# A change to a kernel

A Trainium2 kernel in raw Bass. Each change is traced through the code before it is run; then its result is given, and at the end why.

## The inputs

The reference program's inputs, by name, type and shape:

~~~text
L0_attn_hidden_states: float32 [1, 1024, 512]
L0_attn_Wq: float32 [4096, 512]
L0_attn_bq: float32 [4096]
L0_attn_Wk: float32 [1024, 512]
L0_attn_bk: float32 [1024]
L0_attn_Wv: float32 [1024, 512]
L0_attn_bv: float32 [1024]
L0_attn_Wo: float32 [512, 4096]
L0_attn_M: float32 [8, 128, 128]
L0_attn_z: float32 [8, 128]
L0_ffn_ln_w: float32 [512]
L0_ffn_gate_w: float32 [1792, 512]
L0_ffn_up_w: float32 [1792, 512]
L0_ffn_down_w: float32 [512, 1792]
L1_attn_Wqkv: float32 [512, 544]
L1_attn_Wo: float32 [512, 512]
L1_ffn_base_W: float32 [512, 512]
L1_ffn_gate_W: float32 [28, 512]
L1_ffn_lora_A: float32 [28, 8, 512]
L1_ffn_lora_B: float32 [28, 512, 8]
~~~

## The kernel

This version passes the check below. Parts that the changes do not touch are left out, as marked.

~~~python
from contextlib import ExitStack
import numpy as np
import concourse.bass as bass
from concourse import mybir
F32 = mybir.dt.float32
F32R = mybir.dt.float32r
BF16 = mybir.dt.bfloat16
U32 = mybir.dt.uint32
ALU = mybir.AluOpType
ACT = mybir.ActivationFunctionType
X = mybir.AxisListType.X
P = 128
S = 1024
HID = 512
NT = S // P
KC = HID // P
BANK = 512
LN_EPS = 1e-5
H0, D0, G0 = 8, 128, 4
DEN_EPS = 1e-6
INNER = 1792
NJ = INNER // P
RMS_EPS = 1e-5
HALF = 4
WCH = 2 * KC * P + HID
# ... lines 26 to 33 stand in the diff
STK = 64
BIAS_ROWS = 6
QHI, QLO = BIAS_ROWS, BIAS_ROWS + 2 * D1
VW = 32
# ... lines 38 to 40 left out
NE, RANK, SCALING = 28, 8, 2.0
# ... lines 42 to 44 left out
def split12(v):
    v = np.asarray(v, np.float32)
    hi = ((v.view(np.uint32) + np.uint32(0x800)) & np.uint32(0xFFFFF000)).view(np.float32)
    return hi, (v - hi).astype(np.float32)
def constants():
    slopes = ((2.0 ** (-(2.0 ** -2.0))) ** np.arange(1, H1 + 1, dtype=np.float64)).astype(np.float32)
    s_hi, s_lo = split12(slopes)
    pos = np.arange(S, dtype=np.float32)
# ... lines 53 to 55 left out
    one = np.ones((S, 1), np.float32)
    q_bias = np.stack([one * s_hi, a_hi, a_lo, one * s_lo, b_hi, b_lo], -1)
    q_bias = q_bias.reshape(NT, P, H1 * BIAS_ROWS).transpose(1, 0, 2)
    k_bias = np.stack([pos, one[:, 0], one[:, 0], pos, one[:, 0], one[:, 0]], -1)
    k_bias = k_bias.reshape(NT, P, BIAS_ROWS).transpose(1, 0, 2)
    w0 = w0.reshape(NT, P, PAIRS, 2).transpose(1, 0, 3, 2)
    c = np.arange(P)
    later = np.where(c[None, :] > c[:, None], np.float32(-1e30), np.float32(0))
    masks = np.stack([np.eye(P, dtype=np.float32), later, later.T])
    return {
        "c_ident": np.eye(P, dtype=np.float32),
        "c_masks": masks.transpose(1, 0, 2),
# ... lines 68 to 70 left out
        "c_iota": np.tile(np.arange(NE, dtype=np.float32), (P, 1)),
# ... lines 72 to 117 left out
    for last in left:
        slots[start[NT - 1] - LEAD][3][0].append(last)
    enter, busy, at = [], set(), 0
    for t in range(NT):
        at = max(at, (t + 1) * (t + 2) - 1 + 2)
# ... lines 123 to 129 left out
        at = max(enter[t] + 8, start[NT - 1])
        while at in busy:
# ... lines 132 to 148 left out
        for step, after, place in steps:
            slots[enter[t] + after][4][place].append((t, step))
        for step, after, place in steps3:
# ... lines 152 to 158 left out
def build(nc, A, out):
    ctx = ExitStack()
    with ctx:
        def sb(name, shape, dt=F32):
            return ctx.enter_context(nc.sbuf_tensor(name, shape, dt))
        def sem(name):
            return ctx.enter_context(nc.semaphore(name))
        def sems(name, n):
            return [sem(f"{name}{i}") for i in range(n)]
# ... lines 168 to 172 left out
        lnw = sb("lnw", [P, HID])
        ident = sb("ident", [P, P])
        masks = sb("masks", [P, 3, P], BF16)
# ... lines 176 to 183 left out
        den = sb("den", [P, NT, 3, H0])
# ... lines 185 to 196 left out
        b_at = nc.sbuf_base
        c_at = b_at + 32 * kib + 512
        room = 158 * kib + 512
        sb("arena", [P, room // 4])
        def at(name, start, kb, shape, dt=F32):
            size = int(np.prod(shape[1:])) * mybir.dt.size(dt)
            assert start + int(kb * kib) + size <= b_at + room, (name, start + kb * kib + size - b_at - room)
            return nc.alloc_sbuf_tensor_at(name, shape, dt, offset=start + int(kb * kib))
        mt_hi = at("mt_hi", b_at, 0, [P, KC, S], F32R)
        mt_lo = at("mt_lo", b_at, 16, [P, KC, S], F32R)
        we_hi = at("we_hi", b_at, 0, [P, KC, HID + LG], F32R)
        we_lo = at("we_lo", b_at, 12, [P, KC, HID + LG], F32R)
        lb_hi = at("lb_hi", b_at, 24, [ER // 2, 2, HID], F32R)
# ... lines 210 to 216 stand in the diff
        q0 = at("q0", c_at, 66, [P, H0 * D0])
        e0 = at("e0", c_at, 70, [P, H0 * D0])
        sig = at("sig", c_at, 74, [P, 2, H0 * D0])
        prod = at("prod", c_at, 82, [P, H0 * D0])
        sigt_hi = at("sigt_hi", c_at, 86, [P, H0, P], F32R)
        sigt_lo = at("sigt_lo", c_at, 90, [P, H0, P], F32R)
# ... lines 223 to 228 stand in the diff
        wf_raw = at("wf_raw", c_at, 36, [P, RAW_BUFS, WCH])
        silu = at("silu", c_at, 58, [P, 2, HALF * P])
        hid = at("hid", c_at, 62, [P, 2, HALF * P])
        hid_hi = at("hid_hi", c_at, 66, [P, 2, HALF * P], F32R)
        hid_lo = at("hid_lo", c_at, 70, [P, 2, HALF * P], F32R)
        wkv_raw = at("wkv_raw", c_at, 80, [P, KC, HID + 2 * D1])
        wkv_hi = at("wkv_hi", c_at, 89, [P, KC, HID + 2 * D1], F32R)
        wkv_lo = at("wkv_lo", c_at, 97.5, [P, KC, HID + 2 * D1], F32R)
# ... lines 237 to 250 left out
        ht_lo = at("ht_lo", c_at, 106, [ER // 2, 2, 2, P], F32R)
        attn = nx[:, 1, 0, :]
        at_hi, at_lo = nt_hi[:, 0], nt_lo[:, 0]
        delta3 = at("delta3", c_at, 110, [P, 2, HID])
# ... lines 255 to 260 stand in the diff
        S2 = [psum[:, b, :] for b in (0, 1, 6)]
        S2_LAST = [psum[:, b, :] for b in (6, 0, 1, 2, 3)]
        PV, BG = psum[:, 5, :], psum[:, 4, :]
# ... lines 264 to 271 stand in the diff
        we_in = sems("we_in", 2)
        pre_var, pre_rstd, nx_ready, tr_done, nt_hi_ready, nt_ready = (
            sems(n, PHASES) for n in ("pre_var", "pre_rstd", "nx_ready", "tr_done", "nt_hi_ready", "nt_ready"))
# ... lines 275 to 284 stand in the diff
        wf_hi_ready, wf_ready, g_done, u_done, silu_ready, hid_f_ready, hid_hi_ready, hid_ready, down_done = map(
            sem, ("wf_hi_ready", "wf_ready", "g_done", "u_done", "silu_ready", "hid_f_ready", "hid_hi_ready",
                  "hid_ready", "down_done"))
        wkv_hi_ready, wkv_ready, wo1_hi_ready, wo1_ready = map(
            sem, ("wkv_hi_ready", "wkv_ready", "wo1_hi_ready", "wo1_ready"))
        qkv_done, q_hi_ready, k_hi_ready, v_ready, qs_ready, ks_ready, pads_ready, qs_bias = map(
            sem, ("qkv_done", "q_hi_ready", "k_hi_ready", "v_ready", "qs_ready", "ks_ready", "pads_ready", "qs_bias"))
        ktr_done, kt_ready, qtr_done, qt_act, qt_dve = map(sem, ("ktr_done", "kt_ready", "qtr_done", "qt_act", "qt_dve"))
        s1_done, s1_read, shift_ready, shift_t_ready = map(sem, ("s1_done", "s1_read", "shift_ready", "shift_t_ready"))
        shift_in = sems("shift_in", 2)
        s2_done, p_ready, pv_done, o_read = map(sem, ("s2_done", "p_ready", "pv_done", "o_read"))
        bg_o, bg_o_read, bg_a, at_hi_ready, bg_a_read = map(sem, ("bg_o", "bg_o_read", "bg_a", "at_hi_ready", "bg_a_read"))
        we_hi_ready, we_ready, lb_hi_ready, lb_ready = map(sem, ("we_hi_ready", "we_ready", "lb_hi_ready", "lb_ready"))
        l3_done, gap_ready, gap_exp, hs_ready, ht_done, ht_hi_ready, ht_ready = map(
            sem, ("l3_done", "gap_ready", "gap_exp", "hs_ready", "ht_done", "ht_hi_ready", "ht_ready"))
        out_sem = sem("out_sem")
# ... lines 301 to 309 left out
        early += [[] for t in range(NT + 1 - len(early))]
        early = [[items[len(items) * i // 3:len(items) * (i + 1) // 3] for i in range(3)] for items in early]
        last_use = 4 * batch_base[NT - 1]
        def s1_bank(use):
# ... lines 314 to 319 stand in the diff
            if p in (1, 2):
                return mt_hi[:, :, cols(t)], mt_lo[:, :, cols(t)]
            if p == 3:
                return qt[:, 0:KC, cols(t)], qt[:, KC:2 * KC, cols(t)]
# ... lines 324 to 326 left out
                return nx[:, 1, t % 2, :]
            return (delta3 if p == 3 else delta)[:, t % 2, :]
        def f32(ap):
            return ap.bitcast(F32)
# ... lines 331 to 354 stand in the diff
            for c in range(2 * NJ):
                if c == 0:
                    sp.wait_ge(mw_ready, H0)
                if c >= RAW_BUFS:
                    sp.wait_ge(wf_ready, c - RAW_BUFS + 1)
                sp.dma_start(wf_raw[:, c % RAW_BUFS, :], A["wf"][c % NJ]).then_inc(wf_in[c % RAW_BUFS], 16)
                if c == 4:
                    sp.wait_ge(y_done[0], NT)
                    sp.dma_start(wkv_raw[:], A["wkv"]).then_inc(wkv_in, 16)
                    sp.dma_start(qbias[:].rearrange("p t h b -> p t (h b)"), A["c_qbias"]).then_inc(tab_in, 16)
            for t in range(NT):
                sp.wait_ge(shift_t_ready, t + 1)
                for p in range(2):
                    for part in range(2):
                        row = STK * p + BIAS_ROWS - 2 + part
                        src = (2 * p + part) * PAIRS
                        sp.dma_start(f32(qt[row:row + 1, :, cols(t)]), f32(shift_t[src:src + PAIRS, t % 2, :]))\
                          .then_inc(shift_in[t % 2], 16)
                if t == 1:
                    sp.wait_ge(qs_bias, 2 * NT)
                    sp.wait_ge(ktr_done, NT)
                    sp.dma_start(wo1_raw[:], A["wo1"]).then_inc(wo1_in, 16)
                if t == 2:
                    sp.wait_ge(wo1_ready, 1)
                    for k in range(2):
                        sp.dma_start(we_raw[:, k, :], A["we"][k]).then_inc(we_in[k], 16)
                if t == 4:
                    sp.wait_ge(we_ready, 2)
                    for k in range(2):
                        sp.dma_start(we_raw[:, k, :], A["we"][k + 2]).then_inc(we_in[k], 16)
                    sp.dma_start(lb_raw[:], A["lb"][:, 0, :]).then_inc(lb_in, 16)
                if t == NT - 1:
                    sp.wait_ge(lb_ready, 1)
                    sp.dma_start(lb_raw[:], A["lb"][:, 1, :]).then_inc(lb_in, 16)
            for t in range(NT):
                sp.wait_ge(x_ready[3], t + 1)
                sp.dma_start(out[0, cols(t), :], x[:, t, :]).then_inc(out_sem, 16)
            sp.wait_ge(out_sem, 16 * NT)
        @block.vector
        def _(dve):
            steps = [0]
            def link(ins):
                steps[0] += 1
                ins.then_inc(dve_step, 1)
                dve.wait_ge(dve_step, steps[0])
            def stats(kind, i, src, ready):
                link(dve.bn_stats(bn[:, kind, i, :], src))
                link(dve.bn_aggr(mv[:, kind, i, :], bn[:, kind, i, :]))
                v = mv[:, kind, i, 1:2]
                if kind == 0 and i // NT == 1:
                    ins = dve.tensor_scalar(ve[:, kind, i:i + 1], v, 1.0 + RMS_EPS, LN_EPS * RMS_EPS, ALU.mult, ALU.add)
                else:
                    ins = dve.tensor_scalar(ve[:, kind, i:i + 1], v, LN_EPS, None, ALU.add)
                ins.then_inc(ready, 1)
            def pre_stats(p, t):
                if p == 0:
                    dve.wait_ge(x_in[t], 16)
# ... lines 412 to 414 left out
            def pre_norm(p, t):
                i = p * NT + t
                dve.wait_ge(pre_rstd[p], t + 1)
                if t >= 2:
                    dve.wait_ge(tr_done[p], t - 1)
                dve.tensor_scalar(nx[:, int(p == 1), t % 2, :], x[:, t, :], mv[:, 0, i, 0:1], rstd[:, 0, i:i + 1],
                                  ALU.subtract, ALU.mult).then_inc(nx_unscaled if p == 1 else nx_ready[p], 1)
            def pre_lo(p, t):
                hi, lo = tile_transpose(p, t)
                dve.wait_ge(nt_hi_ready[p], t + 1)
                dve.tensor_tensor(lo, TR[p].rearrange("p (k n) -> p k n", k=KC), f32(hi), ALU.subtract)\
                   .then_inc(nt_ready[p], 1)
# ... lines 427 to 443 stand in the diff
                dve.tensor_tensor(q0[:], Q0.rearrange("p a n -> p (a n)"), bq_b[:], ALU.add).then_inc(q0_ready, 1)
            def sigma(t):
                dve.wait_ge(q0_exp, t + 1)
# ... lines 447 to 449 left out
                dve.scalar_tensor_tensor(sig[:, t % 2, :], e0[:], 1.0, q0[:], ALU.min, ALU.add).then_inc(sig_ready, 1)
            def denominator(t):
                dve.wait_ge(prod_ready, t + 1)
                link(dve.tensor_reduce(den[:, t, 0, :], prod[:].rearrange("p (h d) -> p h d", h=H0), X, ALU.add))
                link(dve.tensor_scalar(den[:, t, 1, :], den[:, t, 0, :], DEN_EPS, None, ALU.add))
                dve.reciprocal(den[:, t, 2, :], den[:, t, 1, :]).then_inc(den_ready, 1)
            def sig_low(t):
                dve.wait_ge(sigt_hi_ready, t + 1)
                dve.tensor_tensor(sigt_lo[:], SIGT.rearrange("p a (h n) -> p (a h) n", h=H0 // 2), f32(sigt_hi[:]),
                                  ALU.subtract).then_inc(sigt_ready, 1)
            def hidden(c):
# ... lines 461 to 464 left out
                dve.tensor_tensor(hid[:, c % 2, :], silu[:, c % 2, :], UP, ALU.mult).then_inc(hid_f_ready, 1)
            def hidden_low(c):
                dve.wait_ge(hid_hi_ready, c + 1)
                dve.tensor_tensor(hid_lo[:, c % 2, :], hid[:, c % 2, :], f32(hid_hi[:, c % 2, :]), ALU.subtract)\
                   .then_inc(hid_ready, 1)
# ... lines 470 to 480 stand in the diff
                    hidden(0)
                if 3 <= i:
                    pre_stats(1, i - 3)
                if i + 2 < NT:
                    pre_stats(0, i + 2)
# ... lines 486 to 503 stand in the diff
                if 3 <= i:
                    pre_lo(1, i - 3)
                if i + 2 < NT:
# ... lines 507 to 514 left out
            for c in range(1, 2 * NJ):
# ... lines 516 to 519 left out
                if 0 <= turned + 1 < HALF:
                    pre_norm(2, turned + 1)
# ... lines 522 to 524 left out
                if c == 2:
                    pre_norm(1, NT - 1)
# ... lines 527 to 535 left out
            def q_low(t):
                dve.wait_ge(q_hi_ready, t + 1)
                s = qs[:, t % 2, :, :]
                dve.scalar_tensor_tensor(s[:, :, QLO:QLO + D1], QP[t % 2].rearrange("p (h d) -> p h d", d=D1), SCALE,
                                         f32(s[:, :, QHI:QHI + D1]), ALU.mult, ALU.subtract).then_inc(qs_ready, 1)
            def k_low(t):
                dve.wait_ge(k_hi_ready, t + 1)
                for r in range(2):
                    ins = dve.tensor_tensor(ks[:, t % 2, r, QHI + D1:QLO], KVP[:, 0:D1],
                                            f32(ks[:, t % 2, r, QHI:QHI + D1]), ALU.subtract)
                    ins.then_inc(ks_ready, 1)
            def q_turned(t, g):
                dve.wait_ge(qtr_done, 4 * t + g + 1)
                dve.tensor_copy(qt[:, 4 * g:4 * g + 4, cols(t)],
                                STKT[g % 2].rearrange("p (j n) -> p j n", j=4)).then_inc(qt_dve, 1)
            def row_maxima(t, n):
                b = t % 2
                use = s1_use[t, n]
                if n < len(pieces[t]):
# ... lines 555 to 568 left out
                    link(dve.tensor_tensor(wshift[:, b, 1, :], w0[:, t, :], m, ALU.subtract))
                    w = wshift[:, b, 1, :]
                    link(dve.tensor_copy(shift[:, b, :, 0, :].bitcast(F32R), w))
                    dve.tensor_tensor(shift[:, b, :, 1, :], w, shift[:, b, :, 0, :], ALU.subtract)\
# ... lines 573 to 595 left out
            def back(t, step):
# ... lines 597 to 613 left out
                elif step == "norm3":
                    pre_norm(3, t)
                elif step == "low3":
                    pre_lo(3, t)
            def gates(t):
# ... lines 619 to 622 left out
                dve.tensor_tensor(prob[:, t, 0:1], top[:, t, 1:2], top[:, t, 0:1], ALU.subtract).then_inc(gap_ready, 1)
# ... lines 624 to 627 left out
                link(dve.tensor_scalar(pr[:, 2:3], pr[:, 1:2], 1.0, None, ALU.add))
# ... lines 629 to 633 left out
                link(dve.tensor_tensor(gate[:, t % 2, 2, :], gate[:, t % 2, 0, :], gate[:, t % 2, 1, :], ALU.add))
                if t >= 2:
                    dve.wait_ge(ht_done, t - 1)
                dve.tensor_tensor(hs[:, t % 2, :].rearrange("p (e r) -> p e r", e=NE),
                                  L3[t % 2][:, NE:LG].rearrange("p (e r) -> p e r", e=NE),
                                  gate[:, t % 2, 2, :].unsqueeze(2).broadcast_to([P, NE, RANK]), ALU.mult)\
                   .then_inc(hs_ready, 1)
            def h_low(t):
                dve.wait_ge(ht_hi_ready, t + 1)
                dve.tensor_tensor(ht_lo[:, t % 2], HT[0:ER // 2, :].rearrange("p (c n) -> p c n", c=2),
                                  f32(ht_hi[:, t % 2]), ALU.subtract).then_inc(ht_ready, 1)
# ... lines 645 to 665 left out
        def _(act):
            def split_hi(dst, src, sem_, scale=1.0):
                act.activation(dst, src, ACT.Copy, scale=scale).then_inc(sem_, 1)
            def pre_hi(p, t):
# ... lines 670 to 673 left out
                split_hi(hi, TR[p].rearrange("p (k n) -> p k n", k=KC), nt_hi_ready[p])
            def post_apply(p, t, y):
                i = p * NT + t
                act.wait_ge(post_rstd[p], t + 1)
                if p == 1:
                    if t >= HALF:
                        act.wait_ge(x_ready[p], t - HALF + 1)
                elif t >= 2:
# ... lines 682 to 693 stand in the diff
                if t:
                    act.wait_ge(y_done[0], t)
                split_hi(sigt_hi[:], SIGT.rearrange("p a (h n) -> p (a h) n", h=H0 // 2), sigt_hi_ready)
            def weight_hi(c):
                act.wait_ge(wf_in[c % RAW_BUFS], 16 * (c // RAW_BUFS + 1))
                if c >= WBUFS:
                    act.wait_ge(down_done, c - WBUFS + 1)
                elif c == 0:
                    act.wait_ge(q0_done, NT)
                split_hi(wf_hi[:, c % WBUFS, :], wf_raw[:, c % RAW_BUFS, :], wf_hi_ready)
            def gate_silu(c):
                act.wait_ge(g_done, c + 1)
                if c >= 2:
                    act.wait_ge(hid_f_ready, c - 1)
                act.activation(silu[:, c % 2, :], GATE, ACT.Silu).then_inc(silu_ready, 1)
            for i in range(NT + 2):
                first, last = (HEADS_AT[i], HEADS_AT[i + 1]) if i < 3 else (0, 0)
                if 1 <= i <= NT:
                    act.wait_ge(den_ready, i)
                    for h in range(H0):
                        w = slice(h * D0, (h + 1) * D0)
                        s = sig[:, (i - 1) % 2, w]
                        ins = act.activation(s, s, ACT.Copy, scale=den[:, i - 1, 2, h:h + 1])
# ... lines 717 to 732 stand in the diff
                if i == NT + 1:
                    gate_silu(0)
                if 3 <= i:
                    pre_hi(1, i - 3)
# ... lines 737 to 740 left out
                if 2 <= i:
                    post_apply(0, i - 2, Y0[i % 2])
                if i == NT:
                    weight_hi(1)
# ... lines 745 to 758 stand in the diff
                    act.wait_ge(wkv_in, 16)
                    split_hi(wkv_hi[:, c - 8], wkv_raw[:, c - 8], wkv_hi_ready)
                if c == NJ:
                    for t in range(HALF):
# ... lines 763 to 765 left out
            for t in range(NT + 1):
                if t >= 1:
                    u = t - 1
                    act.wait_ge(ktr_done, u + 1)
                    for p in range(2):
                        r = slice(STK * p, STK * (p + 1))
                        act.activation(kt[r, p, cols(u)], TR[2][r, 0:P], ACT.Copy).then_inc(kt_ready, 1)
                    for g in (0, 2):
                        act.wait_ge(qtr_done, 4 * u + g + 1)
                        act.activation(qt[:, 4 * g:4 * g + 4, cols(u)],
                                       STKT[g % 2].rearrange("p (j n) -> p j n", j=4), ACT.Copy).then_inc(qt_act, 1)
                if 2 <= t <= HALF + 1:
                    pre_hi(2, t + HALF - 2)
                if t < NT:
                    act.wait_ge(qkv_done, t + 1)
                    if t == 0:
                        act.wait_ge(pads_ready, 4)
                    if t >= 2:
# ... lines 784 to 791 stand in the diff
                    if t >= 2:
                        act.wait_ge(qtr_done, 4 * (t - 1))
                    q = QP[t % 2].rearrange("p (h d) -> p h d", d=D1)
                    act.activation(s[:, :, QHI:QHI + 2 * D1].rearrange("p h (r d) -> p h r d", r=2),
                                   q.unsqueeze(2).broadcast_to([P, H1, 2, D1]), ACT.Copy, scale=SCALE)\
                       .then_inc(q_hi_ready, 1)
            def back(t, step):
                if step in ("copy0", "copy1"):
# ... lines 800 to 803 left out
                    act.activation(o_sb[:, q], PV, ACT.Copy).then_inc(o_read, 1)
                elif step == "high":
# ... lines 806 to 808 left out
                    split_hi(at_hi, BG.rearrange("p (k n) -> p k n", k=KC), at_hi_ready)
# ... lines 810 to 813 left out
            def experts(e):
# ... lines 815 to 819 left out
                else:
                    if 1 <= i <= NT:
# ... lines 822 to 825 left out
                        split_hi(ht_hi[:, t % 2], HT[0:ER // 2, :].rearrange("p (c n) -> p c n", c=2), ht_hi_ready)
# ... lines 827 to 845 left out
        def _(pool):
            steps = [0]
            def link(ins):
                steps[0] += 1
                ins.then_inc(pool_step, 1)
                pool.wait_ge(pool_step, steps[0])
            def power(dst, src):
                return pool.tensor_tensor(dst, src, mhalf[:], ALU.pow)
            def pre_scale(p, t):
                i = p * NT + t
                pool.wait_ge(pre_var[p], t + 1)
# ... lines 857 to 863 stand in the diff
            def post_scale(p, t):
                i = p * NT + t
                pool.wait_ge(post_var[p], t + 1)
                link(power(rstd[:, 1, i:i + 1], ve[:, 1, i:i + 1]))
                m = mv[:, 1, i, 0:1]
                pool.tensor_scalar(m, m, rstd[:, 1, i:i + 1], -1.0, ALU.mult, ALU.mult).then_inc(post_rstd[p], 1)
            def add(p, t):
                pool.wait_ge(delta_ready[p], t + 1)
                pool.tensor_tensor(x[:, t, :], x[:, t, :], delta_of(p, t), ALU.add).then_inc(x_ready[p], 1)
            link(pool.memset(mhalf[:], -0.5))
            link(pool.memset(vals[:], 0.0))
            pool.memset(vals[:, :, D1:D1 + 1], 1.0).then_inc(pads_ready, 1)
            pre_scale(0, 0)
            pre_scale(0, 1)
            def weight_lo(c):
                pool.wait_ge(wf_hi_ready, c + 1)
# ... lines 880 to 896 stand in the diff
                    add(0, i - 2)
                if NT - 1 <= i <= NT:
                    weight_lo(i - NT + 1)
            for c in range(2 * NJ):
# ... lines 901 to 909 left out
                if 0 <= c - NJ - 2 < HALF:
                    add(1, c - NJ - 2)
                if 9 <= c < 9 + KC:
                    k = c - 9
                    pool.wait_ge(wkv_hi_ready, k + 1)
                    pool.tensor_tensor(wkv_lo[:, k], wkv_raw[:, k], f32(wkv_hi[:, k]), ALU.subtract)\
                        .then_inc(wkv_ready, 1)
                if c == 9 + KC:
                    pool.memset(f32(qs[:, :, :, QLO + D1:STK]), 0.0).then_inc(pads_ready, 1)
# ... lines 919 to 921 left out
            pool.wait_ge(down_done, 2 * NJ)
            pool.memset(f32(ks[:, :, :, QLO + D1:STK]), 0.0).then_inc(pads_ready, 1)
            pool.memset(f32(kt[:]), 0.0).then_inc(pads_ready, 1)
            for t in range(HALF, NT):
                post_scale(1, t)
            for t in range(NT):
                b = t % 2
                if t >= 2:
# ... lines 930 to 936 stand in the diff
                if t == 0:
                    add(1, HALF)
                if t == 1:
                    for v in range(HALF + 1, NT):
                        add(1, v)
# ... lines 942 to 947 left out
            pool.tensor_tensor(wo1_lo[:], wo1_raw[:], f32(wo1_hi[:]), ALU.subtract).then_inc(wo1_ready, 1)
            def expert_weights(k):
# ... lines 950 to 952 left out
                pool.tensor_tensor(we_lo[:, k, :], we_raw[:, k % 2, :], f32(we_hi[:, k, :]), ALU.subtract)\
                    .then_inc(we_ready, 1)
            def adapter_weights(c):
# ... lines 956 to 958 left out
                pool.tensor_tensor(lb_lo[:, c, :], lb_raw[:], f32(lb_hi[:, c, :]), ALU.subtract).then_inc(lb_ready, 1)
            for t, kb, p, after, steps_back, e in slots:
                for g in range(5):
                    for u, step in steps_back[g]:
                        if step == "stats":
                            post_scale(2, u)
                        elif step == "apply":
                            add(2, u)
# ... lines 967 to 974 left out
                if e is not None and e % 2 and e // 2 >= 3:
                    post_scale(3, e // 2 - 3)
                    add(3, e // 2 - 3)
        @block.tensor
        def _(pe):
            def product(dst, hi, lo, w_hi, w_lo, first, last):
                pe.matmul(dst, hi, w_hi, start=first, stop=False, skip_group_check=True)
                pe.matmul(dst, hi, w_lo, start=False, stop=False, skip_group_check=True)
                return pe.matmul(dst, lo, w_hi, start=False, stop=last, skip_group_check=True)
            def turn(dst, src):
                return pe.transpose(dst, src, ident[:])
            def pre_turn(p, t):
# ... lines 987 to 992 stand in the diff
            def gate_up(c, part):
                b = c % WBUFS
                tok = slice(c // NJ * HALF * P, (c // NJ + 1) * HALF * P)
                pe.wait_ge(wf_ready, c + 1)
                if c % NJ == 0:
                    pe.wait_ge(nt_ready[1], HALF * (c // NJ + 1))
                dst, start, free, done = ((GATE, GW, silu_ready, g_done), (UP, UW, hid_f_ready, u_done))[part]
# ... lines 1000 to 1003 left out
                for k in range(KC):
                    w = slice(start + k * P, start + (k + 1) * P)
                    pe.matmul(dst, wf_hi[:, b, w], mt_hi[:, k, tok], start=(k == 0), stop=False)
# ... lines 1007 to 1012 stand in the diff
            for i in range(NT + 2):
                if i < NT:
                    pe.wait_ge(nt_ready[0], i + 1)
                    if i:
# ... lines 1017 to 1024 stand in the diff
                    ins.then_inc(q0_done, 1)
                if i < 3:
# ... lines 1027 to 1047 stand in the diff
                if 3 <= i:
                    pre_turn(1, i - 3)
                if i + 2 < NT:
                    pre_turn(0, i + 2)
                if 1 <= i <= NT:
# ... lines 1053 to 1056 left out
                    for h in range(H0):
                        ins = turn(SIGT[:, h // 4, (h % 4) * P:(h % 4 + 1) * P], sig[:, t % 2, h * D0:(h + 1) * D0])
# ... lines 1059 to 1062 left out
            def down(c):
                b, j = c % WBUFS, c % NJ
                pe.wait_ge(hid_ready, c + 1)
                w = slice(DW, DW + HID)
                for m in range(HALF):
                    if c == NJ:
                        pe.wait_ge(delta_ready[1], m + 1)
                    ins = product(Y1[:, m, :], hid_hi[:, c % 2, m * P:(m + 1) * P], hid_lo[:, c % 2, m * P:(m + 1) * P],
# ... lines 1071 to 1073 left out
                if j < NJ - 1:
                    ins.then_inc(down_done, 1)
                else:
                    pe.wait_ge(y_done[1], HALF * (c // NJ + 1))
                    pe.sem_inc(down_done, 1)
# ... lines 1079 to 1091 left out
            def s1_item(t, n):
                use = s1_use[t, n]
                dst = s1_bank(use)
# ... lines 1095 to 1100 left out
                if n == len(pieces[t]):
                    pe.wait_ge(shift_ready, t + 1)
                    pe.transpose(dst[0:STK, 0:P], shift[:, t % 2].rearrange("p q s j -> p (q s j)"), ident[:])\
# ... lines 1104 to 1107 left out
                for i in range(nh):
                    ins = pe.matmul(dst[:, i * kw:(i + 1) * kw], qt[:, j + i, cols(t)], kt[:, q, k0:k0 + kw],
                                    start=(i == 0), stop=not diagonal, skip_group_check=True)
                if diagonal:
                    ins = pe.matmul(dst[:, 0:nh * kw].rearrange("p (h k) -> p h k", h=nh)[:, :, kw - P:kw],
                                    masks[:, 0, :], masks[:, 1, :].unsqueeze(1).broadcast_to([P, nh, P]),
                                    start=False, stop=True, skip_group_check=True)
# ... lines 1115 to 1118 left out
            def turn_keys(u):
                pe.wait_ge(nt_ready[2], min(NT, max(HALF, u + HALF - 1)))
# ... lines 1121 to 1124 left out
                turn(TR[2][:, 0:P], f32(ks[:, u % 2].rearrange("p r c -> p (r c)"))).then_inc(ktr_done, 1)
# ... lines 1126 to 1143 left out
            def early_items(t, place):
                items = early[t][place]
                if items:
                    pe.wait_ge(mask_ready, 1)
# ... lines 1148 to 1153 left out
            for t in range(NT + 1):
                u = t - 1
                if t < NT:
                    pe.wait_ge(nt_ready[2], t + 1)
# ... lines 1158 to 1189 left out
            def s2_piece(use, t, kb, p, g):
                dst = s2_bank(use)
# ... lines 1192 to 1205 left out
            def values(batch, t, kb, p):
# ... lines 1207 to 1209 left out
                for g in range(4):
                    ins = pe.matmul(PV[VW * g:VW * (g + 1), :], vals[:, kb, :],
                                    probs[:, (4 * batch + g) % P_BUFS, :], start=(kb == 0), stop=(kb == t),
                                    skip_group_check=True)
                ins.then_inc(pv_done, 1)
            def back(t, step):
                if step in ("turn0", "turn1"):
# ... lines 1217 to 1220 left out
                    if turned3_before[q][t]:
                        pe.wait_ge(nt_ready[3], turned3_before[q][t])
# ... lines 1223 to 1245 left out
            def experts(e):
                i = e // 2
                if e % 2 == 0 and i < NT:
                    pe.wait_ge(nt_ready[3], i + 1)
# ... lines 1250 to 1301 left out
def layouts(i):
    def hidden_major(w):
        return w.T.reshape(KC, P, w.shape[0]).transpose(1, 0, 2)
    heads = i["L0_attn_Wq"].reshape(H0, G0, D0, HID)[:, 0].reshape(H0 * D0, HID)
    gate, up = (i[f"L0_ffn_{n}_w"].reshape(NJ, P, KC, P).transpose(0, 3, 2, 1).reshape(NJ, P, KC * P)
                for n in ("gate", "up"))
    down = i["L0_ffn_down_w"].T.reshape(NJ, P, HID)
    experts = np.concatenate([i["L1_ffn_base_W"], i["L1_ffn_gate_W"], i["L1_ffn_lora_A"].reshape(ER, HID)])
# ... lines 1310 to 1316 stand in the diff
        "lnw": i["L0_ffn_ln_w"].reshape(1, HID),
        "wf": np.concatenate([gate, up, down], axis=2),
        "wkv": i["L1_attn_Wqkv"].reshape(KC, P, HID + 2 * D1).transpose(1, 0, 2),
        "wo1": i["L1_attn_Wo"].reshape(KC, P, HID).transpose(1, 0, 2),
        "we": experts.T.reshape(KC, P, HID + LG),
        "lb": i["L1_ffn_lora_B"].transpose(0, 2, 1).reshape(2, ER // 2, HID).transpose(1, 0, 2),
    }
def kernel(**inputs):
# ... lines 1325 to 1328 left out
    for name, a in {**layouts({n: np.asarray(v) for n, v in inputs.items()}), **constants()}.items():
        a = np.ascontiguousarray(a)
# ... lines 1331 to 1336 left out
~~~

## The check

Each version is built for the chip and then run in the instruction-level simulator with its race detector on. The run must end, and the outputs must be finite and agree with the reference within bounds. A version can fail by a data race, a semaphore race, a deadlock, NaN or inf, wrong values, a read of memory that it has not written, or a refusal by the build. The simulator fills memory that was never written with NaN and refuses most reads of bytes that still belong to an earlier tile. The race detector takes semaphore waits and drains, with what follows from them, as order. Queue order serves between TensorE's matmuls and transposes, except in the row-tile case below; on another engine it does not order a compute instruction's write after an earlier compute instruction's read, whatever the distance. It also counts as data races, when nothing orders them, two engines on one PSUM bank and 32-partition quadrant, reads included; two matmuls from different row tiles of one tiling mode into one bank and quadrant; and two Pool instructions in which different Q7 cores both read or both write the same 16 partitions, the cores being counted from each operand's start partition. A wait on an engine's compute instruction covers its earlier compute instructions. Most reads of SBUF or PSUM bytes last written under another tensor's name are refused, padding included.

## Change 1, to the kernel above

~~~diff
--- before.py
+++ after.py
@@ -26,8 +26,9 @@
 GW, UW, DW = 0, KC * P, 2 * KC * P
 RAW_BUFS = 3
 WBUFS = 3
-WO_BUFS = 4
+WO_BUFS = 6
 HEADS_AT = (0, 2, 5, 8)
+FOLD_BANKS = (4, 5, 7, 4, 5, 7, 5, 7)
 H1, D1 = 32, 16
 PAIRS = H1 // 2
 SCALE = float(D1) ** -0.5
@@ -210,7 +211,8 @@
         lb_lo = at("lb_lo", b_at, 28, [ER // 2, 2, HID], F32R)
         wq_hi = at("wq_hi", c_at, 0, [P, KC, H0 * D0], F32R)
         wq_lo = at("wq_lo", c_at, 16, [P, KC, H0 * D0], F32R)
-        wo0_raw = at("wo0_raw", b_at, 0, [P, WO_BUFS, G0, HID])
+        wo0_raw = at("wo0_raw", b_at, 0, [P, 4, G0, HID])
+        wo0_more = [at("wo0_raw4", c_at, 32, [P, G0, HID]), at("wo0_raw5", c_at, 44, [P, G0, HID])]
         m_raw = at("m_raw", c_at, 40, [P, H0, D0])
         bq_b = at("bq_b", c_at, 58, [P, H0 * D0])
         z_b = at("z_b", c_at, 62, [P, H0 * D0])
@@ -223,6 +225,7 @@
         mw_hi = at("mw_hi", c_at, 94, [P, H0, HID], F32R)
         mw_lo = at("mw_lo", c_at, 110, [P, H0, HID], F32R)
         wq_raw = at("wq_raw", c_at, 110, [P, KC, H0 * D0])
+        vec = at("vec", c_at, 82, [1, P + 2 * H0 * D0 + HID])
         mask_raw = at("mask_raw", c_at, 54, [P, 3, P])
         wf_hi = at("wf_hi", c_at, 0, [P, WBUFS, WCH], F32R)
         wf_lo = at("wf_lo", c_at, 18, [P, WBUFS, WCH], F32R)
@@ -255,6 +258,7 @@
         psum = ctx.enter_context(nc.psum_tensor("psum", [P, 8, BANK], F32))
         TR = [psum[:, b, :] for b in (6, 7, 6, 4)]
         Q0, SIGT, Y0 = psum[:, 0:2, :], psum[:, 2:4, :], [psum[:, 4, :], psum[:, 5, :]]
+        FOLD = [psum[:, b, :] for b in FOLD_BANKS]
         GATE, UP, Y1 = psum[:, 0, :], psum[:, 1, :], psum[:, 2:6, :]
         QP, KVP, STKT = [psum[:, 0, :], psum[:, 1, :]], psum[:, 7, 0:2 * D1], [psum[:, 4, :], psum[:, 5, :]]
         S1 = [psum[:, b, :] for b in (2, 3, 7)]
@@ -264,8 +268,9 @@
         O3, L3 = [psum[:, b, :] for b in (0, 1, 5, 6)], [psum[:, 2, 0:LG], psum[:, 3, 0:LG]]
         HT = psum[:, 7, 0:2 * P]
         x_in = sems("x_in", NT)
-        id_in, mask_in, bz_in, m_in, tab_in, lnw_in = map(sem, ("id_in", "mask_in", "bz_in", "m_in", "tab_in", "lnw_in"))
-        wq_in = sems("wq_in", KC)
+        id_in, bq_in, row_in, m_in, tab_in = map(sem, ("id_in", "bq_in", "row_in", "m_in", "tab_in"))
+        row_spread, row_ready = map(sem, ("row_spread", "row_ready"))
+        wq_in = sems("wq_in", 2 * KC)
         wo0_in = sems("wo0_in", WO_BUFS)
         wf_in = sems("wf_in", RAW_BUFS)
         wkv_in, wo1_in, lb_in = sem("wkv_in"), sem("wo1_in"), sem("lb_in")
@@ -275,10 +280,10 @@
         nx_unscaled = sem("nx_unscaled")
         y_done, post_var, post_rstd, delta_ready, x_ready = (
             sems(n, PHASES) for n in ("y_done", "post_var", "post_rstd", "delta_ready", "x_ready"))
-        dve_step, act_step, pool_step = sem("dve_step"), sem("act_step"), sem("pool_step")
+        dve_step, pool_step = sem("dve_step"), sem("pool_step")
         mask_ready = sem("mask_ready")
         wq_hi_ready, wq_ready = map(sem, ("wq_hi_ready", "wq_ready"))
-        mw_done, mw_hi_ready, mw_ready = map(sem, ("mw_done", "mw_hi_ready", "mw_ready"))
+        wo_paired, mw_done, mw_hi_ready, mw_ready = map(sem, ("wo_paired", "mw_done", "mw_hi_ready", "mw_ready"))
         q0_done, q0_ready, q0_exp, q0_relu, sig_ready, prod_ready, den_ready, sig_scaled = map(
             sem, ("q0_done", "q0_ready", "q0_exp", "q0_relu", "sig_ready", "prod_ready", "den_ready", "sig_scaled"))
         sigt_done, sigt_hi_ready, sigt_ready = map(sem, ("sigt_done", "sigt_hi_ready", "sigt_ready"))
@@ -314,6 +319,11 @@
             return S1[use % (S1_BUFS if use >= s1_first else 2)]
         def s2_bank(use):
             return S2[use % S2_BUFS] if use < last_use else S2_LAST[(use - last_use) % len(S2_LAST)]
+        def wo0(h):
+            b = h % WO_BUFS
+            return wo0_raw[:, b] if b < 4 else wo0_more[b - 4][:]
+        def wq_piece(w, i):
+            return w[:, i % KC, i // KC * HID:(i // KC + 1) * HID]
         def cols(t):
             return slice(t * P, (t + 1) * P)
         def tile_transpose(p, t):
@@ -331,24 +341,39 @@
         block = ctx.enter_context(nc.Block())
         @block.sync
         def _(sp):
-            sp.dma_start(x[:, 0, :], A["x"][0, 0:P, :]).then_inc(x_in[0], 16)
-            sp.dma_start(ident[:], A["c_ident"]).then_inc(id_in, 16)
-            sp.dma_start(x[:, 1, :], A["x"][0, P:2 * P, :]).then_inc(x_in[1], 16)
-            for k in range(KC):
-                sp.dma_start(wq_raw[:, k, :], A["wq"][:, k, :]).then_inc(wq_in[k], 16)
-            sp.dma_start(bq_b[:], A["bq"].broadcast_to([P, H0 * D0])).then_inc(bz_in, 16)
-            sp.dma_start(z_b[:], A["z"].broadcast_to([P, H0 * D0])).then_inc(bz_in, 16)
-            sp.dma_start(mask_raw[:], A["c_masks"]).then_inc(mask_in, 16)
-            sp.dma_start(m_raw[:], A["m"]).then_inc(m_in, 16)
-            for h in range(H0):
-                if 1 <= h < NT - 1:
-                    sp.dma_start(x[:, h + 1, :], A["x"][0, (h + 1) * P:(h + 2) * P, :]).then_inc(x_in[h + 1], 16)
+            def tile_in(t):
+                sp.dma_start(x[:, t, :], A["x"][0, cols(t), :]).then_inc(x_in[t], 16)
+            def wq_piece_in(i):
+                sp.dma_start(wq_piece(wq_raw, i), wq_piece(A["wq"], i)).then_inc(wq_in[i], 16)
+            def output_in(h):
                 if h >= WO_BUFS:
                     sp.wait_ge(mw_done, h - WO_BUFS + 1)
-                sp.dma_start(wo0_raw[:, h % WO_BUFS], A["wo0"][h].rearrange("p (g n) -> p g n", g=G0))\
-                  .then_inc(wo0_in[h % WO_BUFS], 16)
-                if h == 1:
-                    sp.dma_start(lnw[:], A["lnw"].broadcast_to([P, HID])).then_inc(lnw_in, 16)
+                sp.dma_start(wo0(h), A["wo0"][h].rearrange("p (g n) -> p g n", g=G0)).then_inc(wo0_in[h % WO_BUFS], 16)
+            tile_in(0)
+            sp.dma_start(ident[:], A["c_ident"]).then_inc(id_in, 16)
+            sp.dma_start(vec[:, 0:P + H0 * D0], A["bq"]).then_inc(bq_in, 16)
+            wq_piece_in(0)
+            tile_in(1)
+            for i in range(1, 2 * KC):
+                wq_piece_in(i)
+            sp.dma_start(vec[:, P + H0 * D0:P + 2 * H0 * D0], A["z"]).then_inc(row_in, 16)
+            sp.dma_start(vec[:, P + 2 * H0 * D0:], A["lnw"]).then_inc(row_in, 16)
+            sp.dma_start(m_raw[:], A["m"]).then_inc(m_in, 16)
+            tile_in(2)
+            output_in(0)
+            output_in(1)
+            output_in(2)
+            tile_in(3)
+            output_in(3)
+            output_in(4)
+            tile_in(4)
+            output_in(5)
+            output_in(6)
+            tile_in(5)
+            output_in(7)
+            tile_in(6)
+            tile_in(7)
+            sp.dma_start(mask_raw[:], A["c_masks"]).then_inc(tab_in, 16)
             sp.dma_start(kbias[:], A["c_kbias"]).then_inc(tab_in, 16)
             sp.dma_start(w0[:], A["c_w0"]).then_inc(tab_in, 16)
             sp.dma_start(iota[:], A["c_iota"]).then_inc(tab_in, 16)
@@ -427,17 +452,17 @@
             def post_stats(p, t, y):
                 dve.wait_ge(y_done[p], t + 1)
                 stats(1, p * NT + t, y, post_var[p])
-            def wq_low(k):
-                dve.wait_ge(wq_hi_ready, k + 1)
-                dve.tensor_tensor(wq_lo[:, k, :], wq_raw[:, k, :], f32(wq_hi[:, k, :]), ALU.subtract)\
+            def wq_low(i):
+                dve.wait_ge(wq_hi_ready, i + 1)
+                dve.tensor_tensor(wq_piece(wq_lo, i), wq_piece(wq_raw, i), f32(wq_piece(wq_hi, i)), ALU.subtract)\
                    .then_inc(wq_ready, 1)
             def mw_low(h):
                 dve.wait_ge(mw_hi_ready, h + 1)
-                dve.tensor_tensor(mw_lo[:, h, :], Y0[h % 2], f32(mw_hi[:, h, :]), ALU.subtract).then_inc(mw_ready, 1)
+                dve.tensor_tensor(mw_lo[:, h, :], FOLD[h], f32(mw_hi[:, h, :]), ALU.subtract).then_inc(mw_ready, 1)
             def q_bias(t):
                 dve.wait_ge(q0_done, t + 1)
                 if t == 0:
-                    dve.wait_ge(bz_in, 32)
+                    dve.wait_ge(row_ready, 1)
                 if t:
                     dve.wait_ge(q0_exp, t)
                     dve.wait_ge(q0_relu, t)
@@ -470,11 +495,11 @@
             pre_stats(0, 0)
             pre_norm(0, 0)
             pre_stats(0, 1)
+            pre_norm(0, 1)
             wq_low(0)
             pre_lo(0, 0)
-            pre_norm(0, 1)
-            for k in range(1, KC):
-                wq_low(k)
+            for i in range(1, 2 * KC):
+                wq_low(i)
             pre_lo(0, 1)
             for i in range(NT + 2):
                 if i == NT + 1:
@@ -486,18 +511,15 @@
                 if 3 <= i:
                     pre_norm(1, i - 3)
                 first, last = (HEADS_AT[i], HEADS_AT[i + 1]) if i < 3 else (0, 0)
-                if i == 0:
-                    dve.wait_ge(mask_in, 16)
-                    dve.tensor_copy(masks[:], mask_raw[:]).then_inc(mask_ready, 1)
                 if i < NT:
                     q_bias(i)
-                for h in range(first, min(first + 2, last)):
-                    mw_low(h)
                 if i + 2 < NT:
                     pre_norm(0, i + 2)
+                for h in range(first, min(first + 1, last)):
+                    mw_low(h)
                 if i < NT:
                     sigma(i)
-                for h in range(first + 2, last):
+                for h in range(first + 1, last):
                     mw_low(h)
                 if 2 <= i:
                     post_stats(0, i - 2, Y0[i % 2])
@@ -682,12 +704,17 @@
                     act.wait_ge(x_ready[p], t - 1)
                 act.activation(delta_of(p, t), y, ACT.Identity, bias=mv[:, 1, i, 0:1],
                                scale=rstd[:, 1, i:i + 1]).then_inc(delta_ready[p], 1)
-            act.wait_ge(wq_in[0], 16)
-            split_hi(wq_hi[:, 0, :], wq_raw[:, 0, :], wq_hi_ready)
+            def wq_high(i):
+                act.wait_ge(wq_in[i], 16)
+                split_hi(wq_piece(wq_hi, i), wq_piece(wq_raw, i), wq_hi_ready)
+            def row_out(dst, src, n):
+                act.wait_ge(row_spread, n)
+                act.activation(dst, src, ACT.Copy).then_inc(row_ready, 1)
+            row_out(bq_b[:], SIGT.rearrange("p a n -> p (a n)"), 1)
+            wq_high(0)
             pre_hi(0, 0)
-            for k in range(1, KC):
-                act.wait_ge(wq_in[k], 16)
-                split_hi(wq_hi[:, k, :], wq_raw[:, k, :], wq_hi_ready)
+            for i in range(1, 2 * KC):
+                wq_high(i)
             pre_hi(0, 1)
             def sig_high(t):
                 act.wait_ge(sigt_done, t + 1)
@@ -717,16 +744,20 @@
                     ins.then_inc(sig_scaled, 1)
                 def mw_high(h):
                     act.wait_ge(mw_done, h + 1)
-                    split_hi(mw_hi[:, h, :], Y0[h % 2], mw_hi_ready)
-                for h in range(first, min(first + 2, last)):
-                    mw_high(h)
+                    split_hi(mw_hi[:, h, :], FOLD[h], mw_hi_ready)
                 if i < NT:
                     act.wait_ge(q0_ready, i + 1)
                     if i:
                         act.wait_ge(sig_ready, i)
                     act.activation(e0[:], q0[:], ACT.Exp).then_inc(q0_exp, 1)
+                for h in range(first, min(first + 1, last)):
+                    mw_high(h)
+                if i < NT:
                     act.activation(q0[:], q0[:], ACT.Relu).then_inc(q0_relu, 1)
-                for h in range(first + 2, last):
+                if i == 0:
+                    row_out(z_b[:], SIGT.rearrange("p a n -> p (a n)"), 2)
+                    row_out(lnw[:], TR[0], 3)
+                for h in range(first + 1, last):
                     mw_high(h)
                 if i == NT - 1:
                     weight_hi(0)
@@ -745,14 +776,14 @@
             for c in range(2 * NJ):
                 if c:
                     gate_silu(c)
+                act.wait_ge(hid_f_ready, c + 1)
+                if c >= 2:
+                    act.wait_ge(down_done, c - 1)
+                split_hi(hid_hi[:, c % 2, :], hid[:, c % 2, :], hid_hi_ready)
                 if c + 2 < 2 * NJ:
                     weight_hi(c + 2)
                 if 0 <= c - NJ - 4 < HALF:
                     pre_hi(2, c - NJ - 4)
-                act.wait_ge(hid_f_ready, c + 1)
-                if c >= 2:
-                    act.wait_ge(down_done, c - 1)
-                split_hi(hid_hi[:, c % 2, :], hid[:, c % 2, :], hid_hi_ready)
                 if c == 3:
                     pre_hi(1, NT - 1)
                 if 8 <= c < 8 + KC:
@@ -784,8 +815,7 @@
                         act.wait_ge(ktr_done, t - 1)
                     kk = ks[:, t % 2, :, :]
                     act.activation(vals[:, t, 0:D1], KVP[:, D1:2 * D1], ACT.Copy).then_inc(v_ready, 1)
-                    act.activation(kk[:, :, QHI:QHI + D1], KVP[:, 0:D1].unsqueeze(1).broadcast_to([P, 2, D1]), ACT.Copy)\
-                       .then_inc(act_step, 1)
+                    act.activation(kk[:, :, QHI:QHI + D1], KVP[:, 0:D1].unsqueeze(1).broadcast_to([P, 2, D1]), ACT.Copy)
                     act.activation(kk[:, :, QLO:QLO + D1], KVP[:, 0:D1].unsqueeze(1).broadcast_to([P, 2, D1]), ACT.Copy)\
                        .then_inc(k_hi_ready, 1)
                     s = qs[:, t % 2, :, :]
@@ -857,7 +887,7 @@
                 power(rstd[:, 0, i:i + 1], ve[:, 0, i:i + 1]).then_inc(pre_rstd[p], 1)
             def weigh(t):
                 if t == 0:
-                    pool.wait_ge(lnw_in, 16)
+                    pool.wait_ge(row_ready, 3)
                 pool.wait_ge(nx_unscaled, t + 1)
                 n = nx[:, 1, t % 2, :]
                 pool.tensor_tensor(n, n, lnw[:], ALU.mult).then_inc(nx_ready[1], 1)
@@ -880,17 +910,28 @@
                 b, r = c % WBUFS, c % RAW_BUFS
                 pool.tensor_tensor(wf_lo[:, b, :], wf_raw[:, r, :], f32(wf_hi[:, b, :]), ALU.subtract)\
                     .then_inc(wf_ready, 1)
+            def pair_wo(h):
+                pool.wait_ge(wo0_in[h % WO_BUFS], 16 * (h // WO_BUFS + 1))
+                w = wo0(h)
+                pool.tensor_tensor(w[:, 0:2], w[:, 0:2], w[:, 2:4], ALU.add).then_inc(wo_paired, 1)
             for i in range(NT + 2):
                 if 3 <= i:
                     pre_scale(1, i - 3)
                 if i + 2 < NT:
                     pre_scale(0, i + 2)
+                for h in (range(0, 3), range(3, 6), range(6, 8))[i] if i < 3 else ():
+                    pair_wo(h)
+                if i == 3:
+                    pool.wait_ge(tab_in, 64)
+                    pool.tensor_copy(masks[:], mask_raw[:]).then_inc(mask_ready, 1)
                 if 3 <= i:
                     weigh(i - 3)
                 if i < NT:
                     pool.wait_ge(sig_ready, i + 1)
                     if i:
                         pool.wait_ge(den_ready, i)
+                    else:
+                        pool.wait_ge(row_ready, 2)
                     pool.tensor_tensor(prod[:], sig[:, i % 2, :], z_b[:], ALU.mult).then_inc(prod_ready, 1)
                 if 2 <= i:
                     post_scale(0, i - 2)
@@ -930,7 +971,7 @@
                     pool.wait_ge(qtr_done, 4 * (t - 1))
                     pool.wait_ge(ktr_done, t - 1)
                 if t == 0:
-                    pool.wait_ge(tab_in, 64)
+                    pool.wait_ge(tab_in, 80)
                 pool.tensor_copy(qs[:, b, :, 0:BIAS_ROWS], qbias[:, t]).then_inc(qs_bias, 1)
                 pool.tensor_copy(ks[:, b, :, 0:BIAS_ROWS],
                                  kbias[:, t, :].unsqueeze(1).broadcast_to([P, 2, BIAS_ROWS])).then_inc(qs_bias, 1)
@@ -987,6 +1028,8 @@
                 pe.wait_ge(nx_ready[p], t + 1)
                 if t:
                     pe.wait_ge(nt_ready[p], t)
+                if p == 0 and t == 2:
+                    pe.wait_ge(row_ready, 3)
                 for k in range(KC):
                     ins = turn(TR[p][:, k * P:(k + 1) * P], nx[:, int(p == 1), t % 2, k * P:(k + 1) * P])
                 ins.then_inc(tr_done[p], 1)
@@ -1007,6 +1050,13 @@
                     pe.matmul(dst, wf_hi[:, b, w], mt_lo[:, k, tok], start=False, stop=False)
                     ins = pe.matmul(dst, wf_lo[:, b, w], mt_hi[:, k, tok], start=False, stop=(k == KC - 1))
                 ins.then_inc(done, 1)
+            def spread(dst, start, n):
+                for i in range(n):
+                    w = slice(P + start + i * HID, P + start + (i + 1) * HID)
+                    ins = pe.matmul(dst[:, i * HID:(i + 1) * HID], vec[:, 0:P], vec[:, w], start=True, stop=True)
+                ins.then_inc(row_spread, 1)
+            pe.wait_ge(bq_in, 16)
+            spread(SIGT.rearrange("p a n -> p (a n)"), 0, 2)
             pe.wait_ge(id_in, 16)
             pre_turn(0, 0)
             pre_turn(0, 1)
@@ -1017,8 +1067,8 @@
                         pe.wait_ge(q0_ready, i)
                     for n in range(2):
                         for k in range(KC):
-                            if i == 0 and n == 0:
-                                pe.wait_ge(wq_ready, k + 1)
+                            if i == 0:
+                                pe.wait_ge(wq_ready, n * KC + k + 1)
                             w = slice(n * HID, (n + 1) * HID)
                             ins = product(Q0[:, n, :], nt_hi[:, i % 2, k], nt_lo[:, i % 2, k],
                                           wq_hi[:, k, w], wq_lo[:, k, w], k == 0, k == KC - 1)
@@ -1027,21 +1077,28 @@
                     if i == 0:
                         pe.wait_ge(m_in, 16)
                     for h in range(HEADS_AT[i], HEADS_AT[i + 1]):
-                        pe.wait_ge(wo0_in[h % WO_BUFS], 16 * (h // WO_BUFS + 1))
-                        if h >= 2:
-                            pe.wait_ge(mw_ready, h - 1)
-                        for g in range(G0):
-                            ins = pe.matmul(Y0[h % 2], m_raw[:, h], wo0_raw[:, h % WO_BUFS, g],
-                                            start=(g == 0), stop=(g == G0 - 1), skip_group_check=True)
+                        pe.wait_ge(wo_paired, h + 1)
+                        earlier = [e for e in range(h) if FOLD_BANKS[e] == FOLD_BANKS[h]]
+                        if earlier:
+                            pe.wait_ge(mw_ready, earlier[-1] + 1)
+                        for g in range(2):
+                            ins = pe.matmul(FOLD[h], m_raw[:, h], wo0(h)[:, g],
+                                            start=(g == 0), stop=(g == 1), skip_group_check=True)
                         ins.then_inc(mw_done, 1)
+                        if h == 0:
+                            pe.wait_ge(row_in, 32)
+                            pe.wait_ge(row_ready, 1)
+                            spread(SIGT.rearrange("p a n -> p (a n)"), H0 * D0, 2)
+                            pe.wait_ge(nt_ready[0], 2)
+                            spread(TR[0], 2 * H0 * D0, 1)
                 if 2 <= i:
                     t = i - 2
                     pe.wait_ge(sigt_ready, t + 1)
-                    if t == 0:
-                        pe.wait_ge(mw_ready, H0)
                     if t >= 2:
                         pe.wait_ge(delta_ready[0], t - 1)
                     for h in range(H0):
+                        if t == 0:
+                            pe.wait_ge(mw_ready, max(h, 3) + 1)
                         ins = product(Y0[t % 2], sigt_hi[:, h], sigt_lo[:, h], mw_hi[:, h], mw_lo[:, h],
                                       h == 0, h == H0 - 1)
                     ins.then_inc(y_done[0], 1)
@@ -1310,7 +1367,8 @@
     return {
         "x": i["L0_attn_hidden_states"],
         "wq": hidden_major(heads),
-        "bq": i["L0_attn_bq"].reshape(H0, G0, D0)[:, 0].reshape(1, H0 * D0),
+        "bq": np.concatenate([np.ones((1, P), np.float32), i["L0_attn_bq"].reshape(H0, G0, D0)[:, 0].reshape(1, H0 * D0)],
+                             axis=1),
         "z": i["L0_attn_z"].reshape(1, H0 * D0),
         "m": i["L0_attn_M"].transpose(2, 0, 1),
         "wo0": i["L0_attn_Wo"].reshape(HID, H0, G0, D0).transpose(1, 3, 2, 0).reshape(H0, D0, G0 * HID),
~~~

### Trace

1. The hunks, in order.
- Constants: WO_BUFS 4→6; FOLD_BANKS added.
- Arena: wo0_raw fixed at 4 slots; wo0_raw4 at c_at+32K, wo0_raw5 at +44K; vec [1, 2688] at +82K.
- PSUM: FOLD gives the fold products banks 4, 5, 7.
- Semaphores: bq_in, row_in, row_spread, row_ready, wo_paired new; wq_in 8, wo0_in 6; act_step, mask_in, bz_in, lnw_in gone.
- Helpers: wo0(h), wq_piece.
- SP: new load order; single-row loads into vec; mask under tab_in.
- DVE: wq halves, FOLD in mw_low, row_ready wait in q_bias, mask copy removed, loop order.
- ACT: wq halves, row_out for bq_b, z_b, lnw; mw_high moved; split of hid earlier; act_step increment dropped.
- Pool: pair_wo, mask copy, waits on row_ready and tab_in.
- PE: spread (K=1 matmuls), two-step fold, waits.
- Host: 128 ones placed before bq.

2. Space. Each wo0 slot is 4*512*4 = 8 KiB: 32–40K and 44–52K. m_raw occupies 40–44K, mask_raw 54–55.5K, wq_lo ends at 32K. wf_raw (36–54K) is loaded after `sp.wait_ge(mw_ready, H0)`, hence after all folds. wf_lo (18–36K) first appears in weight_lo(0) at i = 7, gated by wf_hi_ready, itself fed by wf_in. The new slots are closed.

3. Output slots. h = 6 reuses slot 0 after mw_done 1 and h = 7 reuses slot 1 after mw_done 2. Pool's pair_wo reads and writes the slot, then wo_paired releases the fold that raises mw_done. Waits for h = 6, 7 are 32; for h = 0..5, 16. Since the second load follows mw_done, no two loads fill one wait. Adding `w[:, 0:2]` and `w[:, 2:4]` makes g0+g2 and g1+g3, whose two products sum all four groups.

4. FOLD. h = 3 shares bank 4 with h = 0 and waits mw_ready 1; h = 4 waits 2; h = 5 waits 3; h = 6 (bank 5) waits 5; h = 7 (bank 7) waits 6. The ACT read precedes the DVE read through mw_hi_ready, so mw_ready covers both. Y0[0], bank 4, begins after mw_ready 4, covering h = 3. Its later heads wait up to 8, before bank 5 is rewritten and before pre_turn(1, 0) uses bank 7.

5. Could SP hang? output_in(6) waits mw_done 1, needing wo0 0, m_in and wq, all issued earlier. tile_in(5) comes after that and is needed only at i = 3. output_in(7) needs mw_done 2, which lies behind row_in 32, row_ready 1 and nt_ready[0] 2; each is fed by loads already issued. It does not hang.

6. tab_in: mask, kbias, w0 and iota give 64. qbias is issued at c = 4 after wf_ready 2, which Pool raises at i = 8, after its own wait for 64 at i = 3. The wait for 80 then covers all five. mask_ready is still raised once, by Pool.

7. ACT to kk: writes columns 6–22 and 38–54, disjoint; k_hi_ready on the second covers the first. Dropping act_step removes no shown wait.

8. Row 1 of the spread: PE waits bq_in 16, uses ones at vec[0:128] and bq after it. lhsT [1,128], rhs [1,512], one bank each for banks 2 and 3: legal. ACT copies to bq_b, row_ready = 1, and q_bias(0) waits for it. The z spread waits row_in 32 and row_ready 1 before rewriting SIGT. The lnw spread waits nt_ready[0] 2, so bank 6 has been read; pre_turn(0, 2) waits row_ready 3. PSUM use is ordered.

9. Who else touches vec's bytes? vec spans 82K to 92.5K on partition 0: ones 82–82.5K, bq 82.5–86.5K, z 86.5–90.5K, lnw 90.5–92.5K. prod is `at("prod", c_at, 82, ...)`, 82–86K on all partitions. Its first writer is Pool at i = 0: `pool.tensor_tensor(prod[:], sig[:, i % 2, :], z_b[:], ALU.mult)`. Its waits are sig_ready 1 and `pool.wait_ge(row_ready, 2)`. The question is whether the third spread, which reads `vec[:, 0:P]` (the ones, 82–82.5K), is finished by then.

10. Follow row_ready 2. ACT raises it with the z_b copy, after `act.wait_ge(row_spread, 2)`. row_spread 2 rides on the last z matmul. PE then waits nt_ready[0] 2 and issues the lnw matmul, raising row_spread 3. Thus row_ready 2 covers PE only as far as the z matmuls; the lnw matmul comes later on that queue and is not implied.

11. Does sig_ready 1 supply the order? DVE before sigma(0) at i = 0 runs pre_stats(0, 2), q_bias(0), pre_norm(0, 2) (tr_done 1), mw_low(0) (mw_hi_ready 1, from mw_done 1, before both later spreads). sigma(0) waits q0_exp 1; three of its lines are left out, unchanged by the diff, so they cannot name row_spread or row_ready. q0_exp and q0_relu are both raised by ACT before its row_out calls. Pool's earlier work, pre_scale(0, 2) and pair_wo(0..2), waits on pre_var and wo0_in. No shown wait joins Pool to the lnw matmul. The Trainium skill's overview describes the engines as independent instruction streams synchronised only through semaphores, so the Pool write and PE read of partition 0, bytes 82–82.5K, are unordered.

12. The rest of vec: z is read before row_ready 2; sigt_hi and sigt_lo are written by ACT and DVE at i ≥ 1, after ACT's row_out 3. Weigh waits row_ready 3 for lnw. These close.

13. Forecast: one fault remains, present on every schedule as a missing order: prod's first write against the third spread's read of the ones. By likely timing PE reads first, while ACT is still copying z_b, so values would come out right; the race detector should report the pair. No deadlock or build refusal was found.

Verdict before the run: it fails with a data race (chance of passing: 7 in 100).

### Result

The version failed with a data race.

~~~text
RaceCondition: Single-core race (core 0)
WRITE(prod_66) without proper synchronization with prior op READ(vec_72) which is PE instruction #39, but this WRITE is only synchronized with PE instructions through #38.
Prior Instruction I-4160 :  PE Matmult wait:S[nt_ready0]>=2 out=[dt.float32@psum_set+3072:[[4096, 128], [1, 512]]] in=[dt.float32@vec_72_set+2176:[[2688, 1], [1, 512]], dt.float32@vec_72_set:[[2688, 1], [1, 128]]] start_tensor_calc=True stop_tensor_calc=True tile_size=(32, 128) tile_position=(0, 0)  update:S[row_spread]++1
Current Instruction I-3673 :  PL TensorTensor wait:S[row_ready]>=2 out=[dt.float32@prod_66_set:[[1024, 128], [1, 1024]]] in=[dt.float32@sig_65_set:[[2048, 128], [1, 1024]], dt.float32@z_b_62_set:[[1024, 128], [1, 1024]]] op=AluOpType.mult  update:S[prod_ready]++1
~~~

## Trying a fix

Steps 9 to 11 found this fault: READ(vec_72), PE instruction #39, is the lnw `spread` with its nt_ready0 wait, and WRITE(prod_66) is Pool's first product. Its row_ready>=2 reaches only #38, the last z matmul. The third count must be awaited.

~~~diff
--- before.py
+++ after.py
@@ -932,5 +932,5 @@
                         pool.wait_ge(den_ready, i)
                     else:
-                        pool.wait_ge(row_ready, 2)
+                        pool.wait_ge(row_ready, 3)
                     pool.tensor_tensor(prod[:], sig[:, i % 2, :], z_b[:], ALU.mult).then_inc(prod_ready, 1)
                 if 2 <= i:
~~~

ACT raises row_ready to 3 only after row_spread 3, which the lnw matmul itself raises, so the write of `prod` follows every read of `vec`. ACT and PE reach that count without `prod_ready`, and Pool has already paired heads 0 to 2, so no cycle appears. No space or count changes. The remaining risk is a second fault, hidden by the first, in the change's many other waits. Chance of passing: 88 in 100.

The patched version passed the check.

The run confirms that `row_ready` 3 orders the first write of `prod` after the lnw `spread` and that nothing deadlocks; the patched version was not run on a chip. The patch cures the fault. It also holds Pool's first product behind ACT's copy into `lnw`, which the product does not read; the race asked only for the order after that `spread`, which `row_spread` 3 marks. The printed code shows no second place to mend.

## Why change 1 failed

The deciding rule comes from the Trainium skill's architecture overview: engines run in parallel, only semaphores order them, and unsynced access to the same memory is a real hazard. On a chip the lnw broadcast could be scaled by `prod` values; neither version was run on a chip. The kernel before the change had no `vec` under `prod`, and loaded `lnw` by a broadcasting DMA.

The trace in hindsight. The forecast was right, and by the real cause. Steps 9 to 11 decided it; 9 and 10 hold, and 11 reaches the right end with one clause too wide. It puts `q0_exp` and `q0_relu` before ACT's `row_out` calls, but the call for `bq_b` comes before both; only the calls for `z_b` and `lnw` come after their first counts, and that is all the argument needs. Step 11 leaned on three unprinted lines of `sigma`, on the ground that the diff leaves them alone, so they cannot name the new semaphores; that they give no order through another semaphore is shown only by the message. The patched version passed with a single changed wait, so the check found no further fault in what steps 2 to 8 and 12 closed, in the simulator. Step 13's timing guess, that PE reads first, was not measured on a chip.

To carry over. When a staging buffer is laid over a later buffer's bytes, list every reader of each part, shared operands such as a ones row included, and check that the overwriting engine's waits cover all of them, directly or through other waits, not merely the one that produced its own operand.
